# A change to a kernel

A Trainium2 kernel in raw Bass. Each change is traced through the code before it is run; then its result is given, and at the end why.

## The inputs

From the reference program:

~~~python
kernel_name = 'mk_decoder_preln_d2_seqx_r4_f2d535'
~~~

The reference program's inputs, by name, type and shape:

~~~text
x: float32 [8, 256, 256]
ctx_1024: float32 [8, 256, 256]
mask_SxS2_ik0: int32 [256, 256]
L0_attn_W_Q: float32 [256, 1024]
L0_attn_b_Q: float32 [1024]
L0_attn_W_K: float32 [256, 256]
L0_attn_b_K: float32 [256]
L0_attn_W_V: float32 [256, 256]
L0_attn_b_V: float32 [256]
L0_attn_sink_scalars: float32 [64]
L0_attn_v_nulls: float32 [4, 256]
L0_attn_W_O: float32 [4, 256, 256]
L0_attn_W_O_bias: float32 [4, 256]
L0_xattn_Wq: float32 [256, 256]
L0_xattn_bq: float32 [256]
L0_xattn_Wk: float32 [256, 256]
L0_xattn_bk: float32 [256]
L0_xattn_Wv: float32 [256, 256]
L0_xattn_bv: float32 [256]
L0_xattn_scale: float32 [1, 1, 256]
L0_ffn_Wq: float32 [16, 64, 256]
L0_ffn_Wk: float32 [16, 64, 256]
L0_ffn_Wv: float32 [8, 64, 256]
L0_ffn_Ws: float32 [16, 8, 256]
L0_ffn_Wd: float32 [16, 8, 256]
L0_ffn_Wo: float32 [8, 256, 64]
L1_attn_context: float32 [2, 512, 192]
L1_attn_Wq: float32 [256, 1024]
L1_attn_Wk: float32 [192, 1024]
L1_attn_Wv: float32 [192, 1024]
L1_attn_Wout: float32 [1024, 256]
L1_attn_bout: float32 [256]
L1_xattn_w_q: float32 [256, 1024]
L1_xattn_w_k: float32 [256, 1024]
L1_xattn_w_v: float32 [256, 1024]
L1_xattn_out_w: float32 [256, 1024]
L1_xattn_out_b: float32 [256]
L1_ffn_w_in: float32 [1024, 256]
L1_ffn_w_out: float32 [256, 512]
L1_ffn_w1: float32 [1024, 256]
L1_ffn_w2: float32 [8, 256, 512]
L1_ffn_wg: float32 [2, 256]
L1_ffn_we: float32 [8, 256]
L1_ffn_gb: float32 [2]
L1_ffn_eb: float32 [8]
~~~

## The kernel

This version passes the check below. Parts that the changes do not touch are left out, as marked.

~~~python
# ... lines 1 to 4 stand in the diff
from concourse import mybir
F32 = mybir.dt.float32
I32 = mybir.dt.int32
F32R = mybir.dt.float32r
ALU = mybir.AluOpType
ACT = mybir.ActivationFunctionType
AX = mybir.AxisListType
P = 128
B, T, D = 8, 256, 256
TILES = B * T // P
TT = T // P
CC = D // P
LN_EPS = 1e-5
class Scope:
# ... lines 19 to 22 left out
    def sb(self, name, shape, dtype=F32):
        return self.stack.enter_context(self.nc.sbuf_tensor(f"{self.prefix}_{name}", shape, dtype))
    def sem(self, name):
        handle = Scope.semaphores.enter_context(self.nc.semaphore(f"{self.prefix}_{name}"))
        Scope.of_stage.append(handle)
        return handle
    def sems(self, name, n):
        return [self.sem(f"{name}{i}") for i in range(n)]
class Steps:
    def __init__(self, eng, sem, base=0, per=None):
        self.eng, self.sem, self.base, self.per, self.n = eng, sem, base, per, 0
    def did(self, instruction):
        instruction.then_inc(self.sem, 1)
        self.n += 1
    def wait(self):
        self.eng.wait_ge(self.sem, self.base + self.n)
    def link(self, instruction):
        self.did(instruction)
        self.wait()
    def end(self):
        assert self.per is None or self.n == self.per, (self.n, self.per)
def alone(eng, sem, value, passed):
    eng.wait_ge(sem, value)
    eng.sem_inc(passed, 1)
# ... lines 47 to 50 left out
HERE, AHEAD, OLD = "new", "ahead", "old"
def wait(eng, sem, value):
    if not isinstance(value, int) or value > 0:
        eng.wait_ge(sem, value)
def wait_alone(eng, sem, value, passed):
    if not isinstance(value, int) or value > 0:
        alone(eng, sem, value, passed)
# ... lines 58 to 64 left out
def units(b, lag, new, old, count=16):
    for j in range(count):
        v = j - lag
        yield (v % count, b * count + v) if (new if v >= 0 else old) else None
# ... lines 69 to 77 left out
def normalise(nc, norm, x_all, xnT_all, ident, psum, loads, loaded):
    with ExitStack() as stack:
# ... lines 80 to 99 left out
        def _(dve):
# ... lines 101 to 104 left out
            step.wait()
# ... lines 106 to 111 left out
            with dve.Fori(0, B) as b:
                for t in range(TT):
                    dve.wait_ge(transposed[t], b0 + b)
                    tile = b * TT + t
                    dve.tensor_scalar(xn[:, t, :], x_all[:, bass.ds(tile, 1), :], rstd[:, bass.ds(tile, 1)],
                                      shift[:, bass.ds(tile, 1)], ALU.mult, ALU.add).then_inc(normalised[t], 1)
# ... lines 118 to 127 left out
        def _(act):
            act.wait_ge(variance_ready, run + 1)
            act.activation(std[:], mean_var[:, :, 1], ACT.Sqrt, bias=eps[:, 0:1]).then_inc(std_ready, 1)
            with act.Fori(0, B) as b:
                for t in range(TT):
                    act.wait_ge(transposed[t], b0 + b + 1)
# ... lines 134 to 158 stand in the diff
        wq, wqs = s.sb("wq", [P, CC, BR * D]), s.sb("wqs", [P, CC, BR * D])
        wk, wks, wv = s.sb("wk", [P, CC, D]), s.sb("wks", [P, CC, D]), s.sb("wv", [P, CC, D])
        wo = s.sb("wo", [P, BR * CC, D])
        bq = s.sb("bq", [P, 2, 8])
        bk = s.sb("bk", [P, 2, CC])
# ... lines 164 to 170 stand in the diff
        bo = s.sb("bo", [P, BR, D])
        ln_quarter = s.sb("ln_quarter", [P, 1])
        xnT = s.sb("xnT", [P, CC, T])
        rot = [s.sb(f"rot{i}", [P, 2, T]) for i in range(2)]
# ... lines 175 to 190 stand in the diff
        projected, v_done, norm_done, turn_done, out_done = (
            s.sem(n) for n in ("projected", "v_done", "norm_done", "turn_done", "out_done"))
        rot_made, v_taken, norm_taken, turn_taken, out_taken = (
# ... lines 194 to 202 stand in the diff
        x_biased = s.sem("x_biased")
        consts, passed, own = s.sem("consts"), s.sem("passed"), s.sem("own_setup")
# ... lines 205 to 211 stand in the diff
        normalise(nc, norm, x_all, xnT_all, ident, psum, loads, loaded)
        block = stack.enter_context(nc.Block())
# ... lines 214 to 216 left out
                sp.wait_ge(v_done, b)
                sp.dma_start(xnT[:], xnT_all[:, bass.ds(b, 1), :, :]).then_inc(v_x_here, 16)
# ... lines 219 to 242 stand in the diff
                    for sem, value in spare_free:
                        wait(pe, sem, value)
                    if kind in "qk":
                        g = 0 if when == AHEAD else 1
                        lo = i * P if kind == "k" else (2 * i + g) * P
                        for v, weights in enumerate((wk, wks) if kind == "k" else (wq, wqs)):
# ... lines 249 to 252 left out
                        spare_free = [(rot_made, rotations(b, kind, i, when) + 1)]
                    elif kind == "v":
# ... lines 255 to 260 left out
                        spare_free = [(v_taken, bb + 1)]
                    elif kind == "norm":
                        pe.wait_ge(ksq_ready, bb + 1)
                        for g in range(CC):
                            ins = pe.matmul(spare[:, g * T:(g + 1) * T], same_head[:], ksq[:, g, :], start=True, stop=True)
# ... lines 266 to 272 stand in the diff
                        ins.then_inc(regrouped, 1)
                        spare_free = [(regroup_taken, bb * REGROUPS + i + 1)]
                    elif kind == "turn":
                        if i == 0:
                            pe.wait_ge(ctx_ready, bb * 4 + 4)
                        for k in range(4):
                            lo = 8 * (4 * (i % 2) + k)
                            ins = pe.transpose(spare[:, k * P:(k + 1) * P],
                                               ctxn[:, i // 2, lo:lo + 8, :].rearrange("p h d -> p (h d)"), ident[:])
                        ins.then_inc(turn_done, 1)
                        spare_free = [(turn_taken, bb * 4 + i + 1)]
                    else:
                        for t in range(TT):
                            for k in range(8):
# ... lines 287 to 313 stand in the diff
            act.preload_act_table_set("natural_log_exp_and_others")
            act.wait_ge(consts, 1)
            def body(b, new, ahead, old):
                exists = {HERE: new, AHEAD: ahead, OLD: old}
                def take_turned(kind, i, when):
                    if kind == "turn":
                        act.wait_ge(turn_done, (b - 1) * 4 + i + 1)
# ... lines 321 to 374 stand in the diff
                            alone(pool, rot_made, r + 1, passed)
# ... lines 376 to 382 stand in the diff
                                wait_alone(pool, knormed, b + 1, passed)
# ... lines 384 to 404 stand in the diff
                            heads = slice(4 * q4, 4 * q4 + 4)
                            alone(pool, regroup_taken, bb * REGROUPS + i + 1, passed)
                            wait_alone(pool, turn_done, bb * 4, passed)
                            by_t = ctx[:].rearrange("p (r t) h d -> p r t h d", t=TT)
                            c4 = ctxn[:].rearrange("p t (r h) d -> p t r h d", r=BR)
                            for t in range(TT):
                                ins = pool.tensor_tensor(c4[:, t, :, heads, :], by_t[:, :, t, heads, 0:DH],
                                                         vnull[:, :, heads, :], ALU.add)
                            ins.then_inc(null_added, 1)
                            alone(pool, null_added, n4 + 1, passed)
                            alone(pool, inverted, n4 + 1, passed)
                            for t in range(TT):
                                inv = total[:].rearrange("p (r t) h -> p r t h", t=TT)[:, :, t, heads]
# ... lines 418 to 424 stand in the diff
        @block.vector
        def _(dve):
            dve.wait_ge(loaded, 16 * len(loads))
# ... lines 428 to 434 stand in the diff
            step.did(dve.tensor_tensor(vnull[:], vnull[:], by_head.unsqueeze(3).to_broadcast([P, BR, NH, DH]), ALU.mult))
            step.link(dve.tensor_tensor(bo[:, 0:2, :], bo[:, 0:2, :], bo[:, 2:4, :], ALU.add))
            step.link(dve.tensor_tensor(bo[:, 0, :], bo[:, 0, :], bo[:, 1, :], ALU.add))
            dve.tensor_scalar(bo[:, 0, :], bo[:, 0, :], 1.0 / BR, None, ALU.mult).then_inc(consts, 1)
            dve.wait_ge(consts, 1)
            def take_from_spare(b, kind, i, when):
                bb = b + 1 if when == AHEAD else b
                if kind in "qk":
                    r = rotations(b, kind, i, when)
                    bias, col = (bk, i) if kind == "k" else (bq, 2 * i + (0 if when == AHEAD else 1))
                    ps = spare.rearrange("p (v t) -> p v t", v=2)
                    dve.wait_ge(projected, r + 1)
                    wait(dve, rotated, r - 1)
                    for v in range(2):
                        ins = dve.scalar_tensor_tensor(rot[i % 2][:, v, :], ps[:, v, :], bias[:, v, col:col + 1],
                                                       rope[:, v, :], ALU.add, ALU.mult)
# ... lines 451 to 457 stand in the diff
                    ins.then_inc(v_taken, 1)
                elif kind == "norm":
                    dve.wait_ge(norm_done, bb + 1)
                    dve.tensor_scalar(ksq[:].rearrange("p g t -> p (g t)"), spare, 1e-6, None, ALU.max).then_inc(norm_taken, 1)
                elif kind == "regroup":
                    bb = b if when == HERE else b - 1
                    q4 = i // 2
                    heads = slice(4 * q4, 4 * q4 + 4)
                    dve.wait_ge(regrouped, bb * REGROUPS + i + 1)
                    wait(dve, null_added, bb * 4)
                    dve.tensor_copy(ctx[:, 4 * (i % 2):4 * (i % 2) + 4, heads, :],
                                    spare.rearrange("p (a h d) -> p a h d", a=4, h=4)[:, :, :, 0:DH + 1])\
                       .then_inc(regroup_taken, 1)
                    if i % 2:
                        n4 = bb * 4 + q4
                        dve.wait_ge(regroup_taken, bb * REGROUPS + i + 1)
                        wait(dve, ctx_ready, bb * 4)
# ... lines 475 to 481 left out
                        dve.reciprocal(total[:, :, heads], total[:, :, heads]).then_inc(inverted, 1)
                elif kind == "out":
                    dve.wait_ge(out_done, b)
                    dve.wait_ge(x_biased, b)
# ... lines 486 to 533 stand in the diff
HEADS_IN_CHUNK = P // (D // XH)
def linear_attention(nc, norm, x_all, xnT_all, ident, psum, a):
    with ExitStack() as stack:
# ... lines 537 to 541 left out
        same_head = s.sb("same_head", [P, P])
        head_mask = s.sb("head_mask", [P, HEADS_IN_CHUNK])
# ... lines 544 to 546 left out
        v1 = s.sb("v1", [P, TT, CC, P + 1])
        KVW = P + HEADS_IN_CHUNK
        kv = s.sb("kv", [P, CC, KVW])
        qT = s.sb("qT", [P, CC, T])
# ... lines 551 to 558 left out
        q_turned, qT_ready, out_ready, out_taken = (s.sem(n) for n in ("q_turned", "qT_ready", "out_ready", "out_taken"))
# ... lines 560 to 574 left out
        def _(pe):
            pe.wait_ge(loaded, 16 * len(loads))
            with pe.Fori(0, B) as b:
                pe.wait_ge(x_here, b * 16 + 16)
                pe.wait_ge(ctx_here, b * 16 + 16)
                pe.wait_ge(out_taken, b)
# ... lines 581 to 605 left out
        def _(act):
# ... lines 607 to 612 left out
            with act.Fori(0, B) as b:
# ... lines 614 to 625 left out
                act.activation(qT[:], psum[:, 4, :].rearrange("p (c t) -> p c t", c=CC), ACT.Copy).then_inc(qT_ready, 1)
        @block.vector
        def _(dve):
# ... lines 629 to 631 left out
            dve.tensor_scalar(scale_e[:], inv_scale[:], CAP, None, ALU.min).then_inc(consts, 1)
# ... lines 633 to 635 left out
            with dve.Fori(0, B) as b:
                step = Steps(dve, own_dve, b * 9, 9)
                step.wait()
                dve.wait_ge(out_taken, b)
                dve.wait_ge(projected, b * 3 + 1)
                bias = lambda v: v[:].unsqueeze(1).to_broadcast([P, TT, D])
# ... lines 642 to 654 left out
                dve.tensor_tensor(f3[:], f2[:], f[:], ALU.mult).then_inc(cubed, 1)
                dve.wait_ge(sixth, b + 1)
                step.link(dve.reciprocal(factor[:], norm6[:]))
                dve.tensor_tensor(factor[:], factor[:], norm2[:], ALU.mult).then_inc(ratio_ready, 1)
# ... lines 659 to 707 left out
SH, SDH, SE = 16, 64, 8
SG = SH * SE
SPAIRS = SH // 2
# ... lines 711 to 728 left out
def last_in_banks(new, ahead, old):
    exists = {HERE: new, AHEAD: ahead, OLD: old}
    last = {}
    for p in range(SPAIRS):
        for kind, i, when, bank in SW_BEFORE.get(p, []) + SW_BETWEEN.get(p, []):
# ... lines 734 to 750 left out
def switch_attention(nc, norm, x_all, xnT_all, ident, psum, a, ended):
    with ExitStack() as stack:
# ... lines 753 to 776 left out
        qT, kT = s.sb("qT", [P, SPAIRS, T]), s.sb("kT", [P, SPAIRS, T])
# ... lines 778 to 788 left out
        scored, max_ready, exp_done, inverted, scaled, turned, turned_taken, summed, attn_taken = (
            s.sem(n) for n in ("scored", "max_ready", "exp_done", "inverted", "scaled", "turned", "turned_taken",
                               "summed", "attn_taken"))
        regathered, regather_taken, u_ready, uT_taken, out_ready, out_taken = (
# ... lines 793 to 799 left out
        def _(sp):
            sp.dma_start(xnT[:], xnT_all[:, 0]).then_inc(x_here, 16)
            def body(b, more):
                rows = bass.ds(b * T, T)
# ... lines 804 to 1102 left out
AH, AD = 8, 128
KEYS, CTX = 1024, 192
# ... lines 1105 to 1113 left out
        kT = [s.sb(f"kT_{part}", [P, AH, KEYS], F32R) for part in ("hi", "lo")]
        qT = [s.sb(f"qT_{part}", [P, AH, T], F32R) for part in ("hi", "lo")]
# ... lines 1116 to 1124 left out
        q_ready, q_high, q_taken, scored, max_ready, exp_done, turned = (
            s.sem(n) for n in ("q_ready", "q_high", "q_taken", "scored", "max_ready", "exp_done", "turned"))
        half_taken = s.sems("half_taken", 2)
        summed, head_taken, own = s.sem("summed"), s.sem("head_taken"), s.sem("own")
        o_turned, o_turned_taken, out_ready, out_taken = (
            s.sem(n) for n in ("o_turned", "o_turned_taken", "out_ready", "out_taken"))
# ... lines 1131 to 1291 left out
CH, CD = 16, 64
PAIRS = CH // 2
# ... lines 1294 to 1298 left out
def cross_attention1(nc, norm, x_all, xnT_all, ident, psum, a):
    with ExitStack() as stack:
# ... lines 1301 to 1309 left out
        qT, kT = ([s.sb(f"{n}_{part}", [P, PAIRS, T], F32R) for part in ("hi", "lo")] for n in ("qT", "kT"))
# ... lines 1311 to 1316 left out
        loaded, ctx_here, own_setup, passed = (s.sem(n) for n in ("loaded", "ctx_here", "own_setup", "passed"))
        qk_ready, qk_high, qk_taken, v_ready, v_taken = (
            s.sem(n) for n in ("qk_ready", "qk_high", "qk_taken", "v_ready", "v_taken"))
        scored, maxed, max_ready, exp_done, inverted, scaled, turned, turned_taken, summed, oT_ready = (
            s.sem(n) for n in ("scored", "maxed", "max_ready", "exp_done", "inverted", "scaled", "turned",
                               "turned_taken", "summed", "oT_ready"))
        x_biased, out_ready, out_taken, pool_passed = (
            s.sem(n) for n in ("x_biased", "out_ready", "out_taken", "pool_passed"))
# ... lines 1325 to 1430 left out
        def _(act):
            def body(b, new, ahead, old):
                exists = {HERE: new, AHEAD: ahead, OLD: old}
                turning = list(units(b, 2, new, old, PAIRS))
                for p in range(PAIRS):
                    n = b * PAIRS + p
                    if new:
                        act.wait_ge(max_ready, n + 1)
                        wait(act, turned, n + 1 - WRING)
                        for h in range(2):
                            for t in range(TT):
                                ins = act.activation(weights[:, p % WRING, h, t, :], masked_s[:, p % 2, h, t, :], ACT.Exp,
                                                     bias=negmax[:, p, h, t:t + 1], accum_out=sums[:, p, h, t:t + 1])
# ... lines 1444 to 1478 left out
        def _(dve):
# ... lines 1480 to 1483 left out
            def body(b, new, ahead, old):
                exists = {HERE: new, AHEAD: ahead, OLD: old}
# ... lines 1486 to 1530 left out
def experts(nc, norm, x_all, xnT_all, ident, psum, a):
    with ExitStack() as stack:
# ... lines 1533 to 1541 left out
        pair = lambda name, shape: tuple(s.sb(f"{name}_{part}", [P] + shape, F32R) for part in ("hi", "lo"))
        hid_pairs = [pair("w_in", [CC, 2 * HID]), pair("w1", [CC, 2 * HID])]
        out_pairs = [pair("w_out", [KH, D]), pair("w2", [KH, NE * D])]
        half = lambda n: tuple(w[:, n * KH // 2:(n + 1) * KH // 2, :] for w in out_pairs[1])
# ... lines 1546 to 1558 left out
        loaded, x_here, projected, silu_done, hidden_taken = (
            s.sem(n) for n in ("loaded", "x_here", "projected", "silu_done", "hidden_taken"))
        gates_ready, shifted, exp_done, own = s.sem("gates_ready"), s.sem("shifted"), s.sem("exp_done"), s.sem("own")
# ... lines 1562 to 1580 left out
        def _(pe):
            pe.wait_ge(loaded, 16 * len(loads))
            with pe.Fori(0, B) as b:
# ... lines 1584 to 1607 left out
                for t in range(TT):
                    for r in range(NR):
# ... lines 1610 to 1616 left out
                        for k in range(KH):
                            cols = slice(0, D) if r == 0 else slice((r - 1) * 512, r * 512)
# ... lines 1619 to 1623 left out
        def _(act):
# ... lines 1625 to 1632 left out
            with act.Fori(0, B) as b:
# ... lines 1634 to 1636 left out
                act.activation(expd[:], logits[:], ACT.Exp).then_inc(exp_done, 1)
                for n in range(NHID):
# ... lines 1639 to 1641 left out
                    act.activation(silu[:, n % 2, :], psum[:, 4 + n % 3, 0:T], ACT.Silu).then_inc(silu_done, 1)
# ... lines 1643 to 1646 left out
        def _(dve):
# ... lines 1648 to 1651 left out
            with dve.Fori(0, B) as b:
# ... lines 1653 to 1656 left out
                step.wait()
# ... lines 1658 to 1672 left out
                for n in range(NHID):
                    dve.wait_ge(low, hidden_split(b, n - 4) if n >= 4 else x_split(b))
                    dve.wait_ge(silu_done, b * NHID + n + 1)
                    dve.tensor_tensor(hidden[:, n % 4, :], silu[:, n % 2, :], psum[:, 4 + n % 3, T:2 * T],
                                      ALU.mult).then_inc(hidden_taken, 1)
# ... lines 1678 to 1681 left out
                dve.wait_ge(exp_done, b + 1)
# ... lines 1683 to 1698 left out
                for t in range(TT):
                    R0 = (b * TT + t) * NR
                    x_t = x_all[:, bass.ds(b * TT + t, 1), :].rearrange("p a d -> p (a d)")
                    for r in range(NR):
# ... lines 1703 to 1707 left out
                        for half in range(2):
                            e = 2 * (r - 1) + half
                            dve.wait_ge(routed_taken, R0 + r) if half == 0 else step.wait()
# ... lines 1711 to 1719 left out
def build(nc, inputs, out):
    with ExitStack() as stack:
# ... lines 1722 to 1725 left out
        ident = s.sb("ident", [P, P])
        psum = stack.enter_context(nc.psum_tensor("psum", [P, 8, 512], F32))
        x_loaded, stored = s.sem("x_loaded"), s.sem("stored")
        norm = Norm(Scope(nc, stack, "ln"))
        with nc.Block() as block:
            @block.sync
            def _(sp):
                sp.dma_start(ident[:], inputs["ident"]).then_inc(x_loaded, 16)
# ... lines 1734 to 1761 left out
    return np.ascontiguousarray(np.stack([cos, sin], axis=1))
def _blocks(width):
    i = np.arange(P) // width
    return (i[:, None] == i[None, :]).astype(np.float32)
def _layouts(n):
    half = DH // 2
    plain = np.concatenate([np.arange(0, DH, 2), np.arange(1, DH, 2)])
    swapped = np.roll(plain, half)
    cols = {v: (np.arange(BR * NH)[:, None] * DH + p[None, :]).ravel() for v, p in (("", plain), ("s", swapped))}
    out = {"ident": np.eye(P, dtype=np.float32), "x": n["x"]}
    W, bias = n["L0_attn_W_Q"], n["L0_attn_b_Q"]
    out["a0_wq"], out["a0_wqs"] = W[:, cols[""]], W[:, cols["s"]]
    out["a0_bq"] = np.stack([bias[cols[v]].reshape(8, P).T for v in ("", "s")], axis=1)
    W, bias = n["L0_attn_W_K"], n["L0_attn_b_K"]
    out["a0_wk"], out["a0_wks"] = W[:, cols[""][:D]], W[:, cols["s"][:D]]
    out["a0_bk"] = np.stack([bias[cols[v][:D]].reshape(CC, P).T for v in ("", "s")], axis=1)
    out["a0_wv"], out["a0_bv"] = n["L0_attn_W_V"], n["L0_attn_b_V"]
    out["a0_wo"] = n["L0_attn_W_O"].reshape(BR * D, D)
    out["a0_bo"] = n["L0_attn_W_O_bias"].reshape(-1)
    out["a0_vnull"] = n["L0_attn_v_nulls"].reshape(-1)
# ... lines 1782 to 1792 stand in the diff
    out["f0_wq"], out["f0_wk"] = n["L0_ffn_Wq"].reshape(-1, D).T, n["L0_ffn_Wk"].reshape(-1, D).T
    out["f0_wo"] = n["L0_ffn_Wo"].transpose(0, 2, 1).reshape(-1, D)
    out["f0_rev"] = np.arange(8, 0, -1, dtype=np.float32)
# ... lines 1796 to 1820 left out
~~~

## The check

Each version is built for the chip and then run in the instruction-level simulator with its race detector on. The run must end, and the outputs must be finite and agree with the reference within bounds. A version can fail by a data race, a semaphore race, a deadlock, NaN or inf, wrong values, a read of memory that it has not written, or a refusal by the build. The simulator fills memory that was never written with NaN and refuses most reads of bytes that still belong to an earlier tile.

## Change 1, to the kernel above

~~~diff
--- before.py
+++ after.py
@@ -1,4 +1,5 @@
 from contextlib import ExitStack
+import itertools
 import math
 import numpy as np
 import concourse.bass as bass
@@ -134,25 +135,30 @@
                     act.activation(xnT_all[:, bass.ds(b, 1), :, t * P:(t + 1) * P], psT[:, t, 0:CC, :],
                                    ACT.Copy).then_inc(copied[t], 1)
 BR, NH, DH = 4, 16, 16
-NU = NH
-RING = 8
-K1 = BR * T
-UNIT = BR * T + BR * P
+PAIRS_OF_HEADS, QUADS, SLOTS = NH // 2, NH // 4, 3
+PAIR_RING = 4
+COLS = T + P
+VCOLS = 32
 SILU_SCALE = math.pi / math.sqrt(3.0)
 CAP = 44.0
-SOFTPLUS_LAG, THRESHOLD_LAG, SUM_LAG = 1, 6, 8
-SILU_EVERY, SILU_FROM, SILU_TO = 4, 5, 2
-SPARE = {0: [("regroup", 2, OLD), ("regroup", 3, OLD)], 1: [("q", 0, HERE)], 2: [("q", 1, HERE)],
-         3: [("q", 2, HERE), ("q", 3, HERE)], 4: [("regroup", 4, OLD), ("regroup", 5, OLD)], 5: [("k", 0, AHEAD)],
-         6: [("k", 1, AHEAD)], 7: [("v", 0, HERE)], 8: [("regroup", 6, OLD), ("regroup", 7, OLD)],
-         9: [("norm", 0, AHEAD), ("q", 0, AHEAD)], 10: [("turn", 0, OLD), ("turn", 1, OLD)],
-         11: [("turn", 2, OLD), ("turn", 3, OLD)], 12: [("regroup", 0, HERE), ("regroup", 1, HERE)],
-         13: [("q", 1, AHEAD), ("q", 2, AHEAD)], 14: [("q", 3, AHEAD)], 15: [("out", 0, OLD)]}
+FUTURE = -1e30
+BESIDE_SLOT = {(0, 0): [("q", 0, HERE)], (0, 1): [("q", 1, HERE)], (0, 2): [("q", 2, HERE)],
+               (1, 0): [("q", 3, HERE)], (1, 1): [("regroup", 4, OLD), ("regroup", 5, OLD)], (1, 2): [("k", 0, AHEAD)],
+               (2, 0): [("k", 1, AHEAD)], (2, 1): [("v", 0, HERE)],
+               (3, 0): [("regroup", 6, OLD), ("regroup", 7, OLD)], (3, 1): [("norm", 0, AHEAD)], (3, 2): [("q", 0, AHEAD)],
+               (4, 0): [("q", 1, AHEAD)], (4, 1): [("q", 2, AHEAD)], (4, 2): [("q", 3, AHEAD)],
+               (5, 0): [("turn", 0, OLD)], (5, 1): [("turn", 1, OLD)], (5, 2): [("turn", 2, OLD)],
+               (6, 0): [("turn", 3, OLD)], (6, 1): [("out", 0, OLD)], (6, 2): [("regroup", 0, HERE), ("regroup", 1, HERE)],
+               (7, 0): [("regroup", 2, HERE), ("regroup", 3, HERE)]}
 REGROUPS = 8
 ROTATED = 2 + 2 * BR
 def rotations(b, kind, i, when):
     place = i if when == HERE else 4 + i if kind == "k" else 6 + i
     return b * ROTATED + 6 + place
+def quad_at(b, at, new, old):
+    if at >= 0:
+        return (at, b * QUADS + at) if new else None
+    return (QUADS + at, b * QUADS + at) if old else None
 def attention0(nc, norm, x_all, xnT_all, ident, psum, a):
     with ExitStack() as stack:
         s = Scope(nc, stack, "a0")
@@ -164,7 +170,8 @@
         bv = s.sb("bv", [P, D])
         rope = s.sb("rope", [P, 2, T])
         same_head = s.sb("same_head", [P, P])
-        head_mask = s.sb("head_mask", [P, 8])
+        parity = s.sb("parity", [P, 2])
+        future_f, future, ident_r = s.sb("future_f", [P, P]), s.sb("future", [P, P], F32R), s.sb("ident_r", [P, P], F32R)
         sinks = s.sb("sinks", [P, BR * NH])
         sinks_eps = s.sb("sinks_eps", [P, BR, NH])
         vnull = s.sb("vnull", [P, BR, NH, DH])
@@ -175,16 +182,16 @@
         qT = s.sb("qT", [P, CC, BR, T])
         kT = s.sb("kT", [P, CC, T])
         ksq = s.sb("ksq", [P, CC, T])
-        kT_head = s.sb("kT_head", [P, NH, T])
-        v1 = s.sb("v1", [P, TT, NH, DH + 1])
-        e = s.sb("e", [P, 2, UNIT])
-        w = s.sb("w", [P, RING, UNIT])
+        kT_half = s.sb("kT_half", [P, 2, CC, T])
+        v1 = s.sb("v1", [P, TT, NH, VCOLS])
+        e = s.sb("e", [P, SLOTS, 1024])
+        w = s.sb("w", [P, PAIR_RING, 2, BR, COLS])
         sumT = s.sb("sumT", [P, 2, BR * T])
         ctx = s.sb("ctx", [P, BR * TT, NH, DH + 1])
         total = s.sb("total", [P, BR * TT, NH])
         ctxn = s.sb("ctxn", [P, TT, BR * NH, DH])
         ctxT = s.sb("ctxT", [P, TT, 8, P])
-        psS = [psum[:, 3 * i:3 * i + 3, :].rearrange("p k n -> p (k n)") for i in range(2)]
+        psS = [psum[:, 2 * x:2 * x + 2, :].rearrange("p k n -> p (k n)") for x in range(SLOTS)]
         psO = psum[:, 6, :]
         spare = psum[:, 7, :]
         loaded, v_x_here = s.sem("loaded"), s.sem("v_x_here")
@@ -194,9 +201,9 @@
             s.sem(n) for n in ("rot_made", "v_taken", "norm_taken", "turn_taken", "out_taken"))
         rotated, ksq_ready, ln_k, knorm_ready, knormed, kheads_ready = (
             s.sem(n) for n in ("rotated", "ksq_ready", "ln_k", "knorm_ready", "knormed", "kheads_ready"))
-        scored, exp_done, ln_done, softplus_done, masked, silu_done, weights_done, summed, sums_taken = (
-            s.sem(n) for n in ("scored", "exp_done", "ln_done", "softplus_done", "masked", "silu_done",
-                               "weights_done", "summed", "sums_taken"))
+        scored, exp_done, ln_done, capped, silu_done, weights_done, summed, sums_taken = (
+            s.sem(n) for n in ("scored", "exp_done", "ln_done", "capped", "silu_done", "weights_done", "summed",
+                               "sums_taken"))
         regrouped, regroup_taken = s.sem("regrouped"), s.sem("regroup_taken")
         totalled, inverted, null_added, ctx_ready = (
             s.sem(n) for n in ("totalled", "inverted", "null_added", "ctx_ready"))
@@ -205,7 +212,7 @@
         loads = [(wk[:], chunked(a["wk"])), (wks[:], chunked(a["wks"])), (wv[:], chunked(a["wv"])),
                  (wq[:], chunked(a["wq"])), (wqs[:], chunked(a["wqs"])), (wo[:], chunked(a["wo"])),
                  (bq[:], a["bq"]), (bk[:], a["bk"]), (bv[:], over_partitions(a["bv"], D)),
-                 (rope[:], a["rope"]), (same_head[:], a["same_head"]), (head_mask[:], a["head_mask"]),
+                 (rope[:], a["rope"]), (same_head[:], a["same_head"]), (parity[:], a["parity"]), (future_f[:], a["future"]),
                  (sinks[:], over_partitions(a["sinks"], BR * NH)),
                  (vnull[:].rearrange("p r h d -> p (r h d)"), over_partitions(a["vnull"], BR * D)),
                  (bo[:].rearrange("p r d -> p (r d)"), over_partitions(a["bo"], BR * D))]
@@ -219,24 +226,52 @@
         @block.tensor
         def _(pe):
             pe.wait_ge(loaded, 16 * len(loads))
-            def sum_half(b, unit, half):
-                u, n = unit
-                if u == 0 and half == 0:
+            def score_slot(bb, step, x):
+                n, g = bb * PAIRS_OF_HEADS + step, step // 4
+                if x == 0 and step % 4 == 0:
+                    pe.wait_ge(kheads_ready, bb * 2 + g + 1)
+                    pe.wait_ge(rotated, bb * ROTATED + 6 + 4 * g)
+                if not isinstance(n, int) or n > 0:
+                    pe.wait_ge(capped, (n - 1) * SLOTS + x + 1)
+                heads = [4 * (step // 2) + step % 2 + 2 * h for h in range(2)]
+                rows = [slice(32 * (u % 8 // 2), 32 * (u % 8 // 2) + 32) for u in heads]
+                if x < 2:
+                    for h in range(2):
+                        pe.matmul(psum[:, 2 * x + h, :], kT_half[rows[h], step % 2, g, 0:P], qT[rows[h], g, 2 * x:2 * x + 2, :],
+                                  start=True, stop=False)
+                    for h in range(2):
+                        ins = pe.matmul(psum[:, 2 * x + h, :].rearrange("p (r t) -> p r t", r=2)[:, :, 0:P], ident_r[:],
+                                        future[:].unsqueeze(1).to_broadcast([P, 2, P]), start=False, stop=True)
+                else:
+                    for h in range(2):
+                        pe.matmul(psum[:, 4 + h, :], kT_half[rows[h], step % 2, g, P:T], qT[rows[h], g, :, P:T],
+                                  start=True, stop=False)
+                    for h in range(2):
+                        ins = pe.matmul(psum[:, 4 + h, :].rearrange("p (r t) -> p r t", r=BR), ident_r[:],
+                                        future[:].unsqueeze(1).to_broadcast([P, BR, P]), start=False, stop=True)
+                ins.then_inc(scored, 1)
+            def sum_half(b, quad, half):
+                k, n = quad
+                if k == 0 and half == 0:
                     pe.wait_ge(v_taken, b + 1)
                 pe.wait_ge(weights_done, n + 1)
                 wait(pe, sums_taken, 2 * n + half)
-                pe.matmul(psO[0:DH + 1, :], v1[:, 0, u, :], w[:, u % RING, half * 512:(half + 1) * 512],
-                          start=True, stop=False)
-                lo = K1 + half * 256
-                pe.matmul(psO[0:DH + 1, :].rearrange("p (r t) -> p r t", r=2)[:, :, P:T], v1[:, 1, u, :],
-                          w[:, u % RING, lo:lo + 256].rearrange("p (r t) -> p r t", r=2), start=False, stop=True)\
-                  .then_inc(summed, 1)
+                for tile in range(TT):
+                    for h4 in range(4):
+                        branches = w[:, (2 * k + h4 % 2) % PAIR_RING, h4 // 2, 2 * half:2 * half + 2, :]
+                        out = psO[VCOLS * h4:VCOLS * h4 + VCOLS, :].rearrange("p (r t) -> p r t", r=2)
+                        cols, to = (slice(0, T), out) if tile == 0 else (slice(T, COLS), out[:, :, P:T])
+                        ins = pe.matmul(to, v1[:, tile, 4 * k + h4, :], branches[:, :, cols], start=(tile == 0),
+                                        stop=(tile == TT - 1))
+                ins.then_inc(summed, 1)
             def body(b, new, ahead, old):
                 exists = {HERE: new, AHEAD: ahead, OLD: old}
                 of = {HERE: b, AHEAD: b + 1, OLD: b - 1}
-                spare_free = [(out_taken, b - 1), (rot_made, b * ROTATED + (6 if new or ahead else 0))]
-                if old:
-                    spare_free.append((regroup_taken, (b - 1) * REGROUPS + 2))
+                spare_free = []
+                if new and not old:
+                    spare_free = [(rot_made, b * ROTATED + 6)]
+                elif old:
+                    spare_free = [(regroup_taken, (b - 1) * REGROUPS + 4)]
                 def pass_through_spare(kind, i, when):
                     nonlocal spare_free
                     bb = of[when]
@@ -266,7 +301,7 @@
                         ins.then_inc(norm_done, 1)
                         spare_free = [(norm_taken, bb + 1)]
                     elif kind == "regroup":
-                        pe.wait_ge(sums_taken, (bb * NU + i // 2 * 4 + 4) * 2)
+                        pe.wait_ge(sums_taken, (bb * QUADS + i // 2) * 2 + i % 2 + 1)
                         for k in range(4):
                             lo = i % 2 * 512 + k * P
                             ins = pe.transpose(spare[:, k * P:(k + 1) * P], sumT[:, i // 2 % 2, lo:lo + P], ident[:])
@@ -287,27 +322,18 @@
                                 ins = pe.matmul(spare[:, t * D:(t + 1) * D], ctxT[:, t, k, :], wo[:, k, :],
                                                 start=(k == 0), stop=(k == 7))
                         ins.then_inc(out_done, 1)
-                for j, summed_unit in enumerate(units(b, SUM_LAG, new, old)):
-                    beside = [item for item in SPARE[j] if exists[item[2]]]
-                    if summed_unit:
-                        sum_half(b, summed_unit, 0)
-                    for kind, i, when in beside[:-1][0:1]:
-                        pass_through_spare(kind, i, when)
-                    if new:
-                        g, n = j // 8, b * NU + j
-                        if j % 8 == 0:
-                            pe.wait_ge(kheads_ready, b * 2 + g + 1)
-                            pe.wait_ge(rotated, b * ROTATED + 6 + 4 * g)
-                        wait(pe, softplus_done, n - 1)
-                        for half in range(2):
-                            pe.matmul(psS[j % 2][:, half * 512:(half + 1) * 512], kT_head[:, j, 0:P],
-                                      qT[:, g, 2 * half:2 * half + 2, :], start=True, stop=True)
-                        pe.matmul(psS[j % 2][:, K1:UNIT], kT_head[:, j, P:T], qT[:, g, :, P:T],
-                                  start=True, stop=True).then_inc(scored, 1)
-                    if summed_unit:
-                        sum_half(b, summed_unit, 1)
-                    for kind, i, when in beside[1:] or beside:
-                        pass_through_spare(kind, i, when)
+                for step in range(PAIRS_OF_HEADS):
+                    quad = quad_at(b, (step - 3) // 2, new, old) if step % 2 else None
+                    for x in range(SLOTS):
+                        for kind, i, when in BESIDE_SLOT.get((step, x), []):
+                            if exists[when]:
+                                pass_through_spare(kind, i, when)
+                        if step < PAIRS_OF_HEADS - 1 and new:
+                            score_slot(b, step + 1, x)
+                        elif step == PAIRS_OF_HEADS - 1 and ahead:
+                            score_slot(b + 1, 0, x)
+                        if quad and x < 2:
+                            sum_half(b, quad, x)
             over_batches(pe, body)
         @block.scalar
         def _(act):
@@ -321,54 +347,52 @@
                         wait(act, out_done, b - 1)
                         act.activation(ctxT[:, i // 2, 4 * (i % 2):4 * (i % 2) + 4, :],
                                        spare.rearrange("p (k n) -> p k n", k=4), ACT.Copy).then_inc(turn_taken, 1)
-                for j in range(NU):
-                    n = b * NU + j
-                    beside = [item for item in SPARE[j] if exists[item[2]]]
-                    for kind, i, when in beside[:-1][0:1]:
-                        take_turned(kind, i, when)
-                    if new:
-                        act.wait_ge(scored, n + 1)
-                        act.activation(e[:, j % 2, :], psS[j % 2], ACT.Exp).then_inc(exp_done, 1)
-                        act.wait_ge(exp_done, n + 1)
-                        act.activation(e[:, j % 2, :], e[:, j % 2, :], ACT.Ln, bias=1.0).then_inc(ln_done, 1)
-                    for kind, i, when in beside[1:] or beside:
-                        take_turned(kind, i, when)
-                    if ahead and j == 9:
-                        act.wait_ge(norm_taken, b + 2)
-                        act.activation(ksq[:], ksq[:], ACT.Ln).then_inc(ln_k, 1)
-                        act.wait_ge(ln_k, b + 2)
-                        act.activation(ksq[:], ksq[:], ACT.Exp, scale=-0.5, bias=ln_quarter[:, 0:1]).then_inc(knorm_ready, 1)
-                    if j % SILU_EVERY == SILU_EVERY - 1:
-                        those = [v for v in range(j - SILU_FROM, j - SILU_TO + 1) if (new if v >= 0 else old)]
-                        if those:
-                            for v in those:
-                                wu = w[:, v % RING, :]
-                                act.wait_ge(masked, b * NU + v + 1)
-                                act.activation(wu, wu, ACT.Silu, scale=SILU_SCALE).then_inc(silu_done, 1)
+                for step in range(PAIRS_OF_HEADS):
+                    for x in range(SLOTS):
+                        n = (b * PAIRS_OF_HEADS + step) * SLOTS + x
+                        if new:
+                            act.wait_ge(scored, n + 1)
+                            act.activation(e[:, x, :], psS[x], ACT.Exp).then_inc(exp_done, 1)
+                            act.wait_ge(exp_done, n + 1)
+                            act.activation(e[:, x, :], e[:, x, :], ACT.Ln, bias=1.0).then_inc(ln_done, 1)
+                        for kind, i, when in BESIDE_SLOT.get((step, x), []):
+                            if exists[when]:
+                                take_turned(kind, i, when)
+                        if ahead and (step, x) == (3, 2):
+                            act.wait_ge(norm_taken, b + 2)
+                            act.activation(ksq[:], ksq[:], ACT.Ln).then_inc(ln_k, 1)
+                            act.wait_ge(ln_k, b + 2)
+                            act.activation(ksq[:], ksq[:], ACT.Exp, scale=-0.5, bias=ln_quarter[:, 0:1]).then_inc(knorm_ready, 1)
+                        quad = quad_at(b, step // 2 - 1, new, old) if (step % 2, x) == (0, 0) else None
+                        if quad:
+                            k, n = quad
+                            act.wait_ge(capped, (n * 2 + 2) * SLOTS)
+                            for pair in range(2):
+                                for h in range(2):
+                                    wu = w[:, (2 * k + pair) % PAIR_RING, h].rearrange("p r t -> p (r t)")
+                                    act.activation(wu, wu, ACT.Silu, scale=SILU_SCALE).then_inc(silu_done, 1)
                             act.preload_act_table_set("natural_log_exp_and_others")
             over_batches(act, body)
         @block.gpsimd
         def _(pool):
             pool.wait_ge(consts, 1)
-            def head_rows(g, first, last):
-                for u in range(8 * g + first, 8 * g + last):
-                    ins = pool.tensor_scalar(kT_head[:, u, :], kT[:, g, :], head_mask[:, u % 8:u % 8 + 1], 1.0,
+            def head_rows(g):
+                for odd in range(2):
+                    ins = pool.tensor_scalar(kT_half[:, odd, g, :], kT[:, g, :], parity[:, odd:odd + 1], 1.0,
                                              ALU.mult, ALU.mult)
-                    if u % 8 == 7:
-                        ins.then_inc(kheads_ready, 1)
+                ins.then_inc(kheads_ready, 1)
             def body(b, new, ahead, old):
-                softplus_units = list(units(b, SOFTPLUS_LAG, new, old))
-                for j in range(NU):
-                    if softplus_units[j]:
-                        u, n = softplus_units[j]
-                        alone(pool, softplus_done, n + 1, passed)
-                        for part in (w[:, u % RING, 0:K1].rearrange("p (r t) -> p r t", r=BR)[:, :, 0:P],
-                                     w[:, u % RING, K1:UNIT].rearrange("p (r t) -> p r t", r=BR)):
-                            ins = pool.affine_select(out=part, in_=part, compare_op=ALU.is_ge, fill=0.0, base=0,
-                                                     pattern=[[0, BR], [1, P]], channel_multiplier=-1)
-                        ins.then_inc(masked, 1)
-                    for kind, i, when in SPARE[j]:
-                        if kind in "qk" and (new if when == HERE else ahead):
+                exists = {HERE: new, AHEAD: ahead, OLD: old}
+                per_batch = PAIRS_OF_HEADS * SLOTS
+                for step, x in itertools.product(range(PAIRS_OF_HEADS), range(SLOTS)):
+                    if new and (step, x) == (0, 0):
+                        wait_alone(pool, scored, b * per_batch, passed)
+                        alone(pool, knormed, b + 1, passed)
+                        head_rows(1)
+                    for kind, i, when in BESIDE_SLOT.get((step, x), []):
+                        if not exists[when]:
+                            continue
+                        if kind in "qk":
                             g = 0 if when == AHEAD else 1
                             r = rotations(b, kind, i, when)
                             out = kT[:, i, :] if kind == "k" else qT[:, g, i, :]
@@ -376,7 +400,7 @@
                             if kind == "k":
                                 wait_alone(pool, kheads_ready, b * 2 + 2, passed)
                             else:
-                                wait_alone(pool, scored, b * NU + (8 if when == AHEAD else 0), passed)
+                                wait_alone(pool, scored, (b * 2 + (1 if when == AHEAD else 0)) * per_batch // 2, passed)
                             pool.tensor_tensor(out, rot[i % 2][:, 0, :], rot[i % 2][:, 1, :], ALU.add).then_inc(rotated, 1)
                             if kind == "k":
                                 alone(pool, rotated, r + 1, passed)
@@ -384,21 +408,7 @@
                                 ins = pool.tensor_tensor(ksq[:, i, :], out, out, ALU.mult)
                                 if i == 1:
                                     ins.then_inc(ksq_ready, 1)
-                    if new and j < 4:
-                        if j == 0:
-                            wait_alone(pool, scored, b * NU, passed)
-                            alone(pool, knormed, b + 1, passed)
-                        head_rows(1, 2 * j, 2 * j + 2)
-                    if ahead and j == 10:
-                        alone(pool, knorm_ready, b + 2, passed)
-                        pool.tensor_tensor(kT[:], kT[:], ksq[:], ALU.mult).then_inc(knormed, 1)
-                    if ahead and 11 <= j < 15:
-                        if j == 11:
-                            wait_alone(pool, scored, b * NU + 8, passed)
-                            alone(pool, knormed, b + 2, passed)
-                        head_rows(0, 2 * (j - 11), 2 * (j - 11) + 2)
-                    for kind, i, when in SPARE[j]:
-                        if kind == "regroup" and i % 2 and (new if when == HERE else old):
+                        if kind == "regroup" and i % 2:
                             bb = b if when == HERE else b - 1
                             q4 = i // 2
                             n4 = bb * 4 + q4
@@ -418,7 +428,13 @@
                                 ins = pool.tensor_tensor(c4[:, t, :, heads, :], c4[:, t, :, heads, :],
                                                          inv.unsqueeze(3).to_broadcast([P, BR, 4, DH]), ALU.mult)
                             ins.then_inc(ctx_ready, 1)
-                    if old and j == 12:
+                    if ahead and (step, x) == (3, 2):
+                        alone(pool, knorm_ready, b + 2, passed)
+                        pool.tensor_tensor(kT[:], kT[:], ksq[:], ALU.mult).then_inc(knormed, 1)
+                        wait_alone(pool, scored, (b * 2 + 1) * per_batch // 2, passed)
+                        alone(pool, knormed, b + 2, passed)
+                        head_rows(0)
+                    if old and (step, x) == (5, 0):
                         x_b = x_all[:, bass.ds((b - 1) * TT, TT), :]
                         pool.tensor_tensor(x_b, x_b, bo[:, 0:1, :].to_broadcast([P, TT, D]), ALU.add).then_inc(x_biased, 1)
             over_batches(pool, body)
@@ -428,7 +444,9 @@
             step = Steps(dve, own)
             step.did(dve.memset(ln_quarter[:], math.log(0.25)))
             step.did(dve.memset(v1[:, :, :, DH:DH + 1], 1.0))
-            step.did(dve.memset(sumT[:], 0.0))
+            step.did(dve.memset(v1[:, :, :, DH + 1:VCOLS], 0.0))
+            step.did(dve.tensor_copy(future[:], future_f[:]))
+            step.did(dve.tensor_copy(ident_r[:], ident[:]))
             step.link(dve.tensor_scalar(sinks[:], sinks[:], SILU_SCALE, None, ALU.mult))
             by_head = sinks[:].rearrange("p (r h) -> p r h", r=BR)
             step.did(dve.tensor_scalar(sinks_eps[:], by_head, 1e-6 * SILU_SCALE, None, ALU.add))
@@ -451,7 +469,7 @@
                     ins.then_inc(rot_made, 1)
                 elif kind == "v":
                     dve.wait_ge(v_done, bb + 1)
-                    wait(dve, summed, b * NU * 2)
+                    wait(dve, summed, b * QUADS * 2)
                     for t in range(TT):
                         ins = dve.tensor_tensor(v1[:, t, :, 0:DH], spare[:, t * D:(t + 1) * D].rearrange("p (h d) -> p h d", d=DH),
                                                 bv[:].rearrange("p (h d) -> p h d", d=DH), ALU.add)
@@ -486,48 +504,51 @@
                     x_b = x_all[:, bass.ds((b - 1) * TT, TT), :]
                     dve.scalar_tensor_tensor(x_b, spare.rearrange("p (t d) -> p t d", t=TT), 1.0 / BR, x_b,
                                              ALU.mult, ALU.add).then_inc(out_taken, 1)
+            def take_sums(quad, half):
+                k, n = quad
+                dve.wait_ge(summed, 2 * n + half + 1)
+                if half == 0:
+                    wait(dve, regrouped, (n - 1) * 2)
+                dve.tensor_copy(sumT[:, k % 2, half * 512:(half + 1) * 512], psO).then_inc(sums_taken, 1)
+            def threshold(quad):
+                k, n = quad
+                for pair in range(2):
+                    for h in range(2):
+                        dve.wait_ge(silu_done, n * 4 + 2 * pair + h + 1)
+                        for r in range(BR):
+                            part = w[:, (2 * k + pair) % PAIR_RING, h, r, :]
+                            col = r * NH + 4 * k + pair + 2 * h
+                            ins = dve.scalar_tensor_tensor(part, part, sinks[:, col:col + 1], part, ALU.is_ge, ALU.mult)
+                ins.then_inc(weights_done, 1)
             def body(b, new, ahead, old):
                 exists = {HERE: new, AHEAD: ahead, OLD: old}
-                below_sink, summed_units = list(units(b, THRESHOLD_LAG, new, old)), list(units(b, SUM_LAG, new, old))
-                def take_sums(unit, half):
-                    u, n = unit
-                    dve.wait_ge(summed, 2 * n + half + 1)
-                    if u % 4 == 0 and half == 0:
-                        bb = b if u < NU - SUM_LAG else b - 1
-                        wait(dve, regrouped, bb * REGROUPS + 2 * (u // 4) - 2)
-                    lo = 32 * (u % 4)
-                    dve.tensor_copy(sumT[lo:lo + DH + 1, u // 4 % 2, half * 512:(half + 1) * 512], psO[0:DH + 1, :])\
-                       .then_inc(sums_taken, 1)
-                def threshold(unit, branches):
-                    u, n = unit
-                    dve.wait_ge(silu_done, n + 1)
-                    for r in branches:
-                        for part in (w[:, u % RING, r * T:(r + 1) * T], w[:, u % RING, K1 + r * P:K1 + (r + 1) * P]):
-                            ins = dve.scalar_tensor_tensor(part, part, sinks[:, r * NH + u:r * NH + u + 1], part,
-                                                           ALU.is_ge, ALU.mult)
-                    if BR - 1 in branches:
-                        ins.then_inc(weights_done, 1)
-                softplus_units = list(units(b, SOFTPLUS_LAG, new, old))
-                for j in range(NU):
-                    beside = [item for item in SPARE[j] if exists[item[2]]]
-                    if summed_units[j]:
-                        take_sums(summed_units[j], 0)
-                    for kind, i, when in beside[:-1][0:1]:
-                        take_from_spare(b, kind, i, when)
-                    if softplus_units[j]:
-                        u, n = softplus_units[j]
-                        dve.wait_ge(ln_done, n + 1)
-                        wait(dve, summed, (n - RING + 1) * 2)
-                        dve.scalar_tensor_tensor(w[:, u % RING, :], e[:, u % 2, :], CAP, psS[u % 2],
-                                                 ALU.min, ALU.max).then_inc(softplus_done, 1)
-                    if below_sink[j]:
-                        threshold(below_sink[j], (0, 1))
-                    if summed_units[j]:
-                        take_sums(summed_units[j], 1)
-                    if below_sink[j]:
-                        threshold(below_sink[j], (2, 3))
-                    for kind, i, when in beside[1:] or beside:
-                        take_from_spare(b, kind, i, when)
+                for step in range(PAIRS_OF_HEADS):
+                    summed_quad = quad_at(b, (step - 3) // 2, new, old) if step % 2 else None
+                    silu_quad = quad_at(b, step // 2 - 1, new, old) if step % 2 == 0 else None
+                    for x in range(SLOTS):
+                        n = (b * PAIRS_OF_HEADS + step) * SLOTS + x
+                        if new:
+                            if x == 0 and step % 2 == 0:
+                                wait(dve, summed, (b * QUADS + step // 2 - 1) * 2)
+                            dve.wait_ge(ln_done, n + 1)
+                            wu = w[:, step % PAIR_RING]
+                            if x < 2:
+                                for h in range(2):
+                                    by_branch = lambda z: z[:, h * 512:(h + 1) * 512].rearrange("p (r t) -> p r t", r=2)
+                                    ins = dve.scalar_tensor_tensor(wu[:, h, 2 * x:2 * x + 2, 0:T], by_branch(e[:, x, :]), CAP,
+                                                                   by_branch(psS[x]), ALU.min, ALU.max)
+                            else:
+                                by_branch = lambda z: z.rearrange("p (n t) -> p n t", n=2 * BR)
+                                ins = dve.scalar_tensor_tensor(wu[:, :, :, T:COLS].rearrange("p h r t -> p (h r) t"),
+                                                               by_branch(e[:, x, :]), CAP, by_branch(psS[x]), ALU.min, ALU.max)
+                            ins.then_inc(capped, 1)
+                        for kind, i, when in BESIDE_SLOT.get((step, x), []):
+                            if exists[when]:
+                                take_from_spare(b, kind, i, when)
+                        if summed_quad and x < 2:
+                            take_sums(summed_quad, x)
+                        if silu_quad and x == 0:
+                            threshold(silu_quad)
             over_batches(dve, body)
 FOCUS_EPS = 1e-6
 XH = 16
@@ -1782,11 +1803,12 @@
     out["a0_sinks"] = n["L0_attn_sink_scalars"]
     out["a0_rope"] = _rope_tables()
     out["a0_same_head"] = _blocks(DH)
-    out["a0_head_mask"] = np.ascontiguousarray(_blocks(DH)[:, ::DH])
+    out["a0_parity"] = (np.arange(P)[:, None] // DH % 2 == np.arange(2)[None, :]).astype(np.float32)
+    out["a0_future"] = np.where(np.arange(P)[:, None] > np.arange(P)[None, :], FUTURE, 0.0).astype(np.float32)
     for name in ("q", "k", "v"):
         out[f"x0_w{name}"], out[f"x0_b{name}"] = n[f"L0_xattn_W{name}"], n[f"L0_xattn_b{name}"]
     out["x0_scale"] = n["L0_xattn_scale"].reshape(-1)
-    out["x0_same_head"], out["x0_head_mask"] = out["a0_same_head"], out["a0_head_mask"]
+    out["x0_same_head"], out["x0_head_mask"] = out["a0_same_head"], np.ascontiguousarray(_blocks(DH)[:, ::DH])
     out["x0_ctxT"] = n["ctx_1024"].transpose(0, 2, 1).reshape(B * D, T)
     out["f0_wg"] = np.concatenate([n["L0_ffn_Ws"].reshape(-1, D), n["L0_ffn_Wd"].reshape(-1, D)]).T
     out["f0_wv"] = n["L0_ffn_Wv"].reshape(-1, D).T
~~~

### Trace

1. Hunks, in diff order.
   - Import of `itertools`. Constants: `SLOTS` 3, `PAIR_RING` 4, `COLS` 384, `VCOLS` 32, `FUTURE`, table `BESIDE_SLOT`, helper `quad_at`.
   - Buffers: `parity`, `future_f`, `future`, `ident_r`, `kT_half`, `v1` 32 wide, `e` 3×1024, `w` [4,2,4,384]. PSUM: `psS` is banks 0-1, 2-3, 4-5.
   - Semaphores: `capped` replaces `softplus_done` and `masked`. `loads` gains `parity` and `future_f`.
   - PE: `score_slot`, `sum_half` per quad, new `spare_free` start, regroup wait, loop over steps and slots.
   - ACT: exp/ln per slot, Silu per quad. Pool: `head_rows` by parity, no `affine_select`, waits in 24ths.
   - DVE: pad memset, F32R copies, v wait, `take_sums`, `threshold`, cap per slot. Layouts: `a0_parity`, `a0_future`, `x0_head_mask`.

2. Head geometry. Step 0 has heads 0,2; step 1 heads 1,3; step 7 heads 13,15. `rows` for head 13 is 32*(5//2)=64 to 96, holding heads 12 and 13 of chunk 1. `kT_half[..., step % 2, ...]` is scaled by `parity`, 1 where p//16 is odd for odd heads, so head 12's rows are zero. The product over 32 rows is therefore head 13 alone. Starts 0/32/64/96 are legal row tiles.

3. PSUM of a slot. For x<2, bank 2x+h receives 512 columns (branches 2x, 2x+1) with `start=True`, then `ident_r` × `future` adds into columns 0:P of each branch. Could one head's start clear the other's bits? The zero region is one bank, and h=0 and h=1 use different banks. Can a row tile and the full-height mask matmul clash in one bank? The Trainium skill warns about different row tiles of one tiling mode; the mask matmul occupies all row groups, the first matmul's included, and matmuls start and complete in program order. The two head row tiles themselves go to different banks. Closed as far as stated rules reach.

4. Mask values. The product gives out[s,t]=`future[s,t]`, -1e30 where key s exceeds query t. Exp gives 0, Ln with bias 1 gives 0, min with 44 is 0, max with -1e30 is 0, Silu is 0, and the threshold multiplies 0. Elsewhere products are zeros, so an unmasked score is unchanged. Slot 2 masks keys P:T against queries P:T in all four branches. Finite and right. `future` and `ident_r` are written by DVE before `step.link`; PE reaches them through `kheads_ready`, which pool posts after `consts`.

5. Score ring. `score_slot` waits `capped >= (n-1)*3+x+1`. For n=1, x=0 that is 1, the cap of step 0 slot 0, which also follows ACT's exp and ln there. Banks and `e[:, x, :]` are both covered, since ACT waits `scored`. The prologue b=-1 calls `score_slot(0,0,x)` with n=0, no wait, `rotated` 6 (two k, four q) and `kheads_ready` 1. At step 7 of batch b, n=8b+8 waits for step 7's own caps, which DVE reaches from scores issued at step 6. No cycle.

6. `w` ring. Step s writes `w[:, s % 4]`. At even s, x=0, DVE waits `summed >= (4b+s//2-1)*2`. For b=0, s=4 that is 2: quad 0 summed, the previous user of slots 0 and 1. For s=0 of b=1 it is 6, quads 0 to 2 summed, and quad 2 used slots 0 and 1. Quad 0's halves are issued by PE at (3,0) and (3,1), before DVE needs them at (4,0). Every column is written: 0:T from x=0,1, and T:COLS from x=2 as 8 rows of 128.

7. Silu and threshold. At (2,0) ACT waits `capped >= (0*2+2)*3 = 6`, exactly steps 0 and 1. DVE threshold at (2,0) waits `silu_done` 1..4; PE sums at (3,0) after `weights_done` 1. In the epilogue b=8, n=31 and the cap wait is 192 = 8*24. Column `r*NH+4k+pair+2h` matches head 4k+pair+2h.

8. Sums. For h4=3, the slot is 2k+1 and h=1, giving head 4k+3. Output quadrant 32*h4 has M=32; the four starts clear separate quadrants. Tile 1 adds only to queries P:T. Are the 15 extra rows undefined, with the `sumT` memset gone? `memset(v1[:, :, :, DH + 1:VCOLS], 0.0)` writes the pad once, and the v bias add touches only 0:DH, so `psO` has all 128 partitions. The copy fills all of `sumT`. The transpose's `(a h d)` view and `ctx` index agree: column half*512+k*128 is branch 2*half+k//2, tile k%2.

9. `sumT` reuse. Quad n waits `regrouped >= (n-1)*2`. Quad 2 at (7,0) needs 2, from PE's regroups at (6,2). Quad 3 at next (1,0) needs quad 1's regroups from (7,0). Next quad 0 at (3,0) needs quad 2's, from (1,1). Next quad 1 at (5,0) needs quad 3's, from (3,0). PE's regroup wait, `(bb*4+i//2)*2+i%2+1`, is already met by DVE order in each place.

10. Spare bank 7. At b=0 the first item waits `rot_made` 6, the last take of the prologue. At b≥1 it waits `regroup_taken >= (b-1)*8+4`, regroup 3 at (7,0). At b=8 that is 60, also right. Rotation order in `BESIDE_SLOT` is q0-q3 HERE, k0, k1, q0-q3 AHEAD, matching numbers b*10+6 to b*10+15 and alternating `rot[i % 2]`.

11. K and Q rewrites. `head_rows(1)` waits `scored >= 24b`, all old group-1 reads. `head_rows(0)` and AHEAD q wait 24b+12, steps 0 to 3 scored, issued by PE by step 2. AHEAD k waits `kheads_ready` 2b+2, posted at (0,0). Norm at (3,1) needs k1 from (2,0); ACT's norm at (3,2) precedes the multiply; `head_rows(0)` follows `knormed`. At b=-1 the value is -12 and is skipped. In the loop, `* per_batch // 2` divides an expression of the loop variable; whether the builder lowers that is not printed, a residual risk.

12. Other crossings. v at (2,1) waits `summed >= 8b`; quad 3 of the old batch is summed at step 1, and PE's quad 0 waits `v_taken`. Turns at (5,0) to (6,0) follow `ctx_ready` from pool's (3,0); out at (6,1) follows ACT's take of turn 3; `x_biased` is posted at pool's (5,0). Regroup 1 HERE needs `turn_done` 4b, met at (6,0). No wait points forward.

13. Legality and names. Each cap reads one PSUM operand; pool touches only SBUF; the matmul outputs stay in one bank with at most 512 columns. `w` and `e` keep their size and `kT_half` is 12 KiB smaller than `kT_head`, so space shrinks. `x0_head_mask` keeps its old values. Left-out lines could reuse a new constant name, which is not printed.

14. Forecast: no failure found. The riskiest new access is the cap into the four-slot `w`, closed by `wait(dve, summed, (b * QUADS + step // 2 - 1) * 2)`. Remaining doubt is in the division and the mixed row-tile accumulation.

Verdict before the run: it passes the check (chance of passing: 80 in 100).

### Result

The version failed with a data race.

~~~text
PsumBankConflict: PSUM bank conflict (core 0): PE WRITE(psum) and the earlier DVE READ(psum) both use PSUM bank 7, partitions 0-31, and nothing orders them: the earlier instruction is DVE instruction #340 and engine PE is only synchronized with DVE instructions through #339.
Prior Instruction I-3160 : DVE TensorScalarPtr out=[dt.float32@all_x_all_set:R[DVE_tmp_3158][[4096, 128], [1, 512]]] in=[dt.float32@psum_set+3584:[[4096, 128], [1, 512]], 0.25, dt.float32@all_x_all_set:R[DVE_tmp_3158][[4096, 128], [1, 512]]] op0=AluOpType.mult reverse0=False op1=AluOpType.add reverse1=False apply_transpose=False is_tensor_scalar_addr=False is_scalar_tensor_tensor=True is_tensor_tensor_scan=False negate_second_output=False  update:S[a0_out_taken]++1
Current Instruction I-1039 :  PE Matmult wait:S[a0_sums_taken]>=R[PE_tmp_855] out=[dt.float32@psum_set+3584:[[4096, 128], [1, 128]]] in=[dt.float32@all_ident_set:[[128, 128], [1, 128]], dt.float32@a0_sumT_set:[[2048, 128], [1, 128]]] start_tensor_calc=True stop_tensor_calc=True is_transpose=True tile_size=(128, 128) tile_position=(0, 0) 
~~~

## Trying a fix

The message sets the first regroup transpose on PE, writing bank 7, against DVE instruction #340, the read of `spare` that posts `out_taken`; PE knows DVE only through #339. `BESIDE_SLOT` moved `("out", 0, OLD)` from last place to (6, 1), ahead of `("regroup", 0, HERE)` at (6, 2). The `out` branch sets no `spare_free`, so the regroup inherits `turn_taken`. Its `sums_taken` wait for 8b+1 concerns step 3. Between them `score_slot` waits `capped` for step 6, slot 1: the cap just before `out` in DVE's order, hence #339. The change also dropped the old starting entry `(out_taken, b - 1)`. A repair can supply an `out_taken` wait before the next use of bank 7. The `out` branch is the place, as every other kind sets its own there.

~~~diff
--- before.py
+++ after.py
@@ -323,4 +323,5 @@
                                                 start=(k == 0), stop=(k == 7))
                         ins.then_inc(out_done, 1)
+                        spare_free = [(out_taken, bb + 1)]
                 for step in range(PAIRS_OF_HEADS):
                     quad = quad_at(b, (step - 3) // 2, new, old) if step % 2 else None
~~~

For `out` of batch bb = b-1, `out_taken` reaches b = bb+1, so the regroup at (6, 2) starts after DVE's read. No cycle appears: DVE reaches that read after caps of step 6 whose scores PE issued in step 5, and `x_biased` comes from pool's (5, 0). In the epilogue nothing follows `out`. No buffer or semaphore is added. What weighs against it is a later fault, or wrong values, hidden by this early stop. Chance of passing: 85 in 100.

The patched version passed the check.

The pass confirms that the `out_taken` wait orders DVE's take before the regroup, with no deadlock or wrong values behind the old stop; the patched version was not run on a chip. It cures the fault. PE's transposes at (6, 2) may no longer overlap that take, which is order the shared bank needs; `score_slot(b, 7, 2)` behind them already waited for the cap of step 6, slot 2, which DVE runs after the take. The printed branches show no other item without its own release.

## Why change 1 failed

Two engines that share a PSUM bank and quadrant need an order. The Trainium skill's PSUM page says a TensorE write meeting a VectorE read there raises `PSUM_COLLISION` and spoils the read. The transposes could also overwrite the output projection before it is read, so a chip can be harmed. Before the change `out` stood last, and the next body's starting `out_taken` entry protected it.

The trace in hindsight. Step 10 went wrong. It checked only how `spare_free` starts ("At b=0 the first item waits `rot_made` 6") and the rotation numbering, never that each branch hands its own release to the next item. Step 12 checked what precedes `out` ("out at (6,1) follows ACT's take of turn 3") and, for the regroups after it, only `turn_done` for pool's later write of `ctxn`, not the release of bank 7.

Step 1 noted the new `spare_free` start without recording the deleted `(out_taken, b - 1)`. A search of the printed PE code of `attention0` for `out_taken` after the change finds no wait at all. Step 12's "No wait points forward" addresses deadlock, not a missing wait. Step 14's "no failure found" falls with these; its residual doubts, the division and the mixed row tiles, were not the fault, and the patched version passed with both in place.

To carry over. When a schedule table over one shared PSUM bank is reordered, walk consecutive items and name the wait that releases the bank after each, especially for an item that used to be last and was released by a starting entry the change removes.
